# A change to a kernel

A Trainium2 kernel in raw Bass. Each change is traced through the code before it is run; then its result is given, and at the end why.

## The inputs

From the reference program:

~~~python
kernel_name = 'mk_lm_tower_d1_tok_ids1024_r4_ac8eb6'
~~~

The reference program's inputs, by name, type and shape:

~~~text
x: int32 [2, 2048]
L0_tok_emb: float32 [8000, 256]
L0_tok_wq: float32 [256, 256]
L0_tok_bq: float32 [256]
L0_tok_wk: float32 [256, 256]
L0_tok_bk: float32 [256]
L0_tok_wv: float32 [256, 256]
L0_tok_bv: float32 [256]
L0_tok_wo: float32 [256, 256]
L0_tok_bo: float32 [256]
L0_attn_f_in_w: float32 [1024, 256]
L0_attn_f_conv_w: float32 [512, 4]
L0_attn_f_conv_b: float32 [512]
L0_attn_f_xproj_w: float32 [48, 512]
L0_attn_f_dt_w: float32 [512, 16]
L0_attn_f_dt_b: float32 [512]
L0_attn_f_A_log: float32 [512, 16]
L0_attn_f_D: float32 [512]
L0_attn_f_out_w: float32 [256, 512]
L0_attn_b_in_w: float32 [1024, 256]
L0_attn_b_conv_w: float32 [512, 4]
L0_attn_b_conv_b: float32 [512]
L0_attn_b_xproj_w: float32 [48, 512]
L0_attn_b_dt_w: float32 [512, 16]
L0_attn_b_dt_b: float32 [512]
L0_attn_b_A_log: float32 [512, 16]
L0_attn_b_D: float32 [512]
L0_attn_b_out_w: float32 [256, 512]
L0_ffn_U1: float32 [256, 64]
L0_ffn_V1: float32 [64, 1024]
L0_ffn_b1: float32 [1024]
L0_ffn_U2: float32 [1024, 64]
L0_ffn_V2: float32 [64, 256]
L0_ffn_b2: float32 [256]
~~~

## The kernel

This version passes the check below. Parts that the changes do not touch are left out, as marked.

~~~python
import concourse.bass as bass
from concourse import mybir
from contextlib import ExitStack, contextmanager
import numpy as np
FP32 = mybir.dt.float32
F32R = mybir.dt.float32r
I32 = mybir.dt.int32
U32 = mybir.dt.uint32
ALU = mybir.AluOpType
ACT = mybir.ActivationFunctionType
AX = mybir.AxisListType
P = 128
B, S, D = 2, 2048, 256
T = B * S
VOCAB = 8000
H, DK = 16, 16
HG = 4
G = B * H // HG
HP = HG // 2
PARTS = 2
Q_PART = [0, 0, 1]
K_PART = [0, 1, 0]
KQ = DK * len(Q_PART)
KQM = KQ + PARTS
CH = 512
NC = S // CH
NT = S // P
KD = D // P
VW = 32
LN_EPS = 1e-5
DI, DS, DC, R = 512, 16, 4, 16
ND = DI // P
X_DT, X_B, X_C, X_DT2 = 0, 32, 64, 96
XPW = X_DT2 + R
FF, RK = 1024, 64
ONE = 1
@contextmanager
def semaphores(nc):
    taken = []
    def sem(name, start=ONE):
        taken.append(nc.alloc_semaphore(name=name))
        if start:
            nc.sync.sem_inc(taken[-1], start)
        return taken[-1]
    yield sem
    nc.clear_and_free_semaphores(taken)
    nc.all_engine_barrier()
def identity(pool, tile, cleared, done):
    pool.memset(tile, 0.0).then_inc(cleared, 1)
# ... lines 50 to 56 stand in the diff
        def pb(name, shape, dt):
            return ctx.enter_context(nc.psum_tensor(name, shape, dt))
        ident = sb("p_ident", [P, P], FP32)
        w_sb = [sb(f"p_w{n}", [P, KD, D], FP32) for n in "qkv"]
        b_col = [sb(f"p_b{n}", [P, KD], FP32) for n in "qk"]
        bv_row = sb("p_bv", [P, D], FP32)
        NI = T // P
        ids_i = sb("p_ids_i", [NI, P], I32)
        ids_f = sb("p_ids_f", [NI, 4, P], FP32)
        ids_t = sb("p_ids_t", [P, NI], U32)
        ids_c = sb("p_ids_c", [P, 2, 4], U32)
        rows = sb("p_rows", [P, 2, 4, D], FP32)
        hT = sb("p_hT", [P, 2, KD, CH], FP32)
        parts = [sb(f"p_parts{n}", [P, 2, PARTS, KD, CH], F32R) for n in "qk"]
        ps_t = pb("p_ps_t", [P, KD, CH], FP32)
        ps_qk = [pb(f"p_ps_{n}", [P, KD, CH], FP32) for n in "qk"]
        ps_v = pb("p_ps_v", [P, 4, D], FP32)
        ids_in = sem("ids_in")
        w_in = sem("w_in")
        cleared, ident_ok = sem("p_cleared"), sem("p_ident_ok")
        ids_step, ids_col, ids_ok = sem("ids_step"), sem("ids_col"), sem("ids_ok")
        ids_copied = sem("ids_copied")
        rows_in = [sem("rows_in0", 0), sem("rows_in1", 0)]
        rows_free = sem("rows_free")
        ht_ps, ht_ok = sem("ht_ps"), sem("ht_ok")
        mm_done = [sem("q_mm"), sem("k_mm")]
        v_mm, v_ok = sem("v_mm"), sem("v_ok")
# ... lines 84 to 89 stand in the diff
                    for buf in range(2):
                        yield b, j * 2 + buf, b * NC + j * 2 + buf, buf
        with nc.Block() as block:
            @block.sync
            def _(sp):
                sp.dma_start(ids_i[:, :], x.rearrange("b (n p) -> (b n) p", p=P)).then_inc(ids_in, 16)
                for w, src in zip(w_sb, weights):
                    sp.dma_start(w[:, :, :], src.rearrange("(k p) n -> p k n", p=P)).then_inc(w_in, 16)
                for bc, src in zip(b_col, biases):
# ... lines 99 to 110 stand in the diff
            @block.gpsimd
            def _(pool):
                identity(nc.gpsimd, ident[:, :], cleared, ident_ok)
                for b, c, n, buf in chunks(pool):
                    pool.wait_ge(rows_free, ONE + n + 1)
                    pool.wait_ge(ids_ok, ONE + 1)
                    nc.gpsimd.tensor_copy(ids_c[:, buf], ids_t[:, bass.ds(n * 4, 4)]).then_inc(ids_copied, 1)
                    pool.wait_ge(ids_copied, ONE + n + 1)
                    pool.nop(nofuse=True)
                    for t in range(4):
                        nc.gpsimd.indirect_dma_start(
                            rows[:, buf, t], None, emb,
                            bass.IndirectOffsetOnAxis(ids_c[:, buf, t:t + 1], 0)).then_inc(rows_in[buf], 16)
            @block.tensor
            def _(pe):
                pe.wait_ge(ident_ok, ONE + 1)
                pe.wait_ge(ids_step, ONE + 4)
                nc.tensor.transpose(ps_t[:, 0, 0:NI], ids_f[:, 3], ident[0:NI, 0:NI]).then_inc(ids_col, 1)
                pe.sem_inc(rows_free, 2)
                pe.wait_ge(ids_ok, ONE + 1)
                pe.wait_ge(w_in, ONE + 96)
                for b, c, n, buf in chunks(pe):
                    pe.wait_ge(rows_in[buf], (n - buf) * 32 + 64)
                    pe.wait_ge(ht_ok, ONE + n)
                    for t in range(4):
                        for k in range(KD):
                            last = nc.tensor.transpose(ps_t[:, k, t * P:(t + 1) * P],
                                                       rows[:, buf, t, k * P:(k + 1) * P], ident[:, :])
                            if t == 3 and k == KD - 1:
                                last.then_inc(ht_ps, 1)
                    pe.wait_ge(ht_ps, ONE + n + 1)
                    pe.sem_inc(rows_free, 1)
                    pe.wait_ge(ht_ok, ONE + n + 1)
                    for a in range(2):
                        pe.wait_ge(parts_ok[a], ONE + n)
                        for m in range(KD):
                            for k in range(KD):
                                last = nc.tensor.matmul(ps_qk[a][:, m], w_sb[a][:, k, m * P:(m + 1) * P],
                                                        hT[:, buf, k], start=k == 0, stop=k == KD - 1)
                        last.then_inc(mm_done[a], 1)
                    pe.wait_ge(v_ok, ONE + n)
                    for t in range(4):
                        for k in range(KD):
                            last = nc.tensor.matmul(ps_v[:, t], hT[:, buf, k, t * P:(t + 1) * P], w_sb[2][:, k],
                                                    start=k == 0, stop=k == KD - 1)
                    last.then_inc(v_mm, 1)
            @block.scalar
            def _(act):
                act.wait_ge(w_in, ONE + 96)
                for b, c, n, buf in chunks(act):
                    act.wait_ge(ht_ps, ONE + n + 1)
                    nc.scalar.activation(hT[:, buf], ps_t[:, :, :], ACT.Copy).then_inc(ht_ok, 1)
                    for a in range(2):
                        act.wait_ge(mm_done[a], ONE + n + 1)
                        act.wait_ge(stored[a][buf], ONE + (n - buf) * 8 * PARTS)
                        for m in range(KD):
                            nc.scalar.activation(parts[a][:, buf, 0, m], ps_qk[a][:, m], ACT.Identity,
                                                 bias=b_col[a][:, m:m + 1]).then_inc(high_ok[a], 1)
            @block.vector
            def _(dve):
                dve.wait_ge(ids_in, ONE + 16)
                nc.vector.tensor_copy(ids_f[:, 0], ids_i[:, :]).then_inc(ids_step, 1)
                dve.wait_ge(ids_step, ONE + 1)
                nc.vector.tensor_scalar(ids_f[:, 1], ids_f[:, 0], 0.0, float(VOCAB), ALU.is_lt, ALU.mult).then_inc(ids_step, 1)
                dve.wait_ge(ids_step, ONE + 2)
                nc.vector.tensor_tensor(ids_f[:, 2], ids_f[:, 0], ids_f[:, 1], ALU.add).then_inc(ids_step, 1)
                dve.wait_ge(ids_step, ONE + 3)
# ... lines 178 to 183 stand in the diff
                        for m in range(KD):
                            dve.wait_ge(high_ok[a], ONE + KD * n + m + 1)
                            last = nc.vector.scalar_tensor_tensor(
                                out=parts[a][:, buf, 1, m], in0=ps_qk[a][:, m], scalar=b_col[a][:, m:m + 1],
                                in1=parts[a][:, buf, 0, m].bitcast(FP32), op0=ALU.add, op1=ALU.subtract)
                        last.then_inc(parts_ok[a], 1)
                    dve.wait_ge(v_mm, ONE + n + 1)
                    for g in range(H // HG):
                        cols = slice(g * HG * DK, (g + 1) * HG * DK)
                        last = nc.vector.tensor_tensor(
                            v_all[:, bass.ds(b, 1), g, bass.ds(c * 4, 4)].rearrange("p b t d -> p (b t) d"),
# ... lines 195 to 209 stand in the diff
        NM = HG * NC
        BLK = NM * NC
        mx = sb("a_mx", [P, BLK], FP32)
        neg = sb("a_neg", [P, NM], FP32)
        neg_col = sb("a_neg_col", [NM, P], FP32)
        neg_rows = sb("a_neg_rows", [NM, PARTS, P], F32R)
        ps_s = pb("a_ps_s", [P, SR, CH], FP32)
        ps_m = pb("a_ps_m", [P, MR, CH], FP32)
        ps_o = pb("a_ps_o", [P, CH], FP32)
# ... lines 219 to 226 stand in the diff
        pv_done = sem("pv_done")
        o_copied = sem("o_copied")
        o_stored = sem("o_stored")
        m_scored = sem("m_scored")
        m_maxed = sem("m_maxed")
        neg_ok = sem("neg_ok")
        neg_h = sem("neg_h")
        neg_ps, neg_t, neg_in = sem("neg_ps"), sem("neg_t"), sem("neg_in")
        EARLY = 5
        ITEMS = HG * NT
        HEADS = [1, 0, 3, 2]
        NEG = 54
        OPS = 2 * (BLK // MR)
        FIRST_NEG = BLK + 8
        def slot(i):
            return i if i < NEG else i + 1
        def turned(i):
            return ps_s[:, slot(i) % SR]
        def maxed(r, b):
            return 2 * r + b // 2 + 1
        ps_n = ps_s[0:NM, NEG % SR, 0:P]
        def groups(eng, body):
            with eng.Fori(0, (G - 2) // 2) as i:
                for buf in range(2):
                    body(i * 2 + buf, buf, False)
            body(G - 2, 0, False)
            body(G - 1, 1, True)
        def groups_first(eng, body):
            body(0, 0, True, False)
            with eng.Fori(0, (G - 2) // 2) as i:
                body(i * 2 + 1, 1, False, False)
                body(i * 2 + 2, 0, False, False)
            body(G - 1, 1, False, True)
# ... lines 260 to 278 stand in the diff
                        for i in range(PARTS):
                            row = r * (P // 2) + KQ + i
                            dst = q_st[row:row + 1, buf, bass.ds(c, 1)].bitcast(FP32).rearrange("a c h (s n) -> a (c h s) n", n=P)
# ... lines 282 to 292 stand in the diff
                def store_out(g, c):
                    sp.wait_ge(o_copied, ONE + g * NC + c + 1)
                    for h in range(HG):
                        sp.dma_start(o_scr[bass.ds(g, 1), h, :, bass.ds(c * CH, CH)].rearrange("g r s -> (g r) s"),
                                     o_sb[h * VW:h * VW + DK + 1, :]).then_inc(o_stored, 16)
                def body(g, buf, last):
                    with sp.Fori(1, NC) as c:
                        store_neg(g * NC + c, buf, c)
                        store_out(g, c - 1)
                    if not last:
                        store_neg(g * NC + NC, 1 - buf, 0)
                    store_out(g, NC - 1)
                    if not last:
                        if not (isinstance(g, int) and g == G - 2):
                            sp.wait_ge(scored, ONE + (g + 1) * NC * ITEMS)
                            load(g + 2, buf)
                groups(sp, body)
                sp.wait_ge(o_stored, ONE + 16 * HG * G * NC)
            @block.gpsimd
            def _(pool):
                nc.gpsimd.memset(v_st[:, :, :, :, :], 0.0).then_inc(consts, 1)
                pool.wait_ge(consts, ONE + 1)
                nc.gpsimd.memset(v_st[:, :, :, :, DK:DK + 1], 1.0).then_inc(consts, 1)
                pool.wait_ge(consts, ONE + 2)
                identity(nc.gpsimd, ident32[:, :], a_cleared, ident32_ok)
                pool.wait_ge(ident32_ok, ONE + 1)
                for i, first in enumerate((P // 4, 3 * P // 4)):
                    nc.gpsimd.memset(k_st[first:first + P // 4, 1].bitcast(FP32), 1.0).then_inc(ones_ok, 1)
                    pool.wait_ge(ones_ok, ONE + i + 1)
                def stage_v(g, buf):
                    pool.nop(nofuse=True)
                    nc.gpsimd.tensor_copy(
                        v_st[:, buf, :, :, 0:DK],
                        v_all.rearrange("p b g t (h d) -> p (b g) t h d", d=DK)[:, bass.ds(g, 1)]
                        .rearrange("p g t h d -> p (g t) h d")).then_inc(v_staged, 1)
                def low(m):
                    pool.wait_ge(neg_h, ONE + m + 1)
                    pool.nop(nofuse=True)
                    nc.gpsimd.tensor_tensor(neg_rows[:, 1], neg_col[:, :], neg_rows[:, 0].bitcast(FP32), ALU.subtract).then_inc(neg_t, 1)
                stage_v(0, 0)
                low(0)
                def body(g, buf, last):
                    if not last:
                        pool.wait_ge(pv_done, ONE + g * NC * NT)
                        pool.nop(nofuse=True)
                        stage_v(g + 1, 1 - buf)
                    with pool.Fori(1, NC if last else NC + 1) as c:
                        low(g * NC + c)
                groups(pool, body)
            @block.tensor
            def _(pe):
# ... lines 344 to 347 left out
                def max_score(buf, c, i):
                    pair, st, tc, half = i // 32, i // 8 % 4, i // 2 % 4, i % 2
                    row = half * (P // 2)
                    nc.tensor.matmul(ps_m[:, i % MR], q_st[row:row + KQ, buf, c, pair, st * P:(st + 1) * P],
                                     k_st[row:row + KQ, buf, pair, tc * CH:(tc + 1) * CH],
                                     start=True, stop=True).then_inc(m_scored, 1)
                def max_blocks(m, buf, c, first, end, loads):
                    for i in range(first, end):
                        if i % 32 < 2 and loads is not None:
                            pe.wait_ge(loaded[buf][2 * (i // 32) + i % 2], ONE + loads)
# ... lines 358 to 371 left out
                def turned_score(buf, c, t, h):
                    row = h % 2 * (P // 2)
                    nc.tensor.matmul(turned(HG * t + HEADS.index(h)), k_st[row:row + KQM, buf, h // 2, t * P:(t + 1) * P],
                                     q_st[row:row + KQM, buf, c, h // 2], start=True, stop=True).then_inc(scored, 1)
                def values(buf, t, half):
                    cols = slice(half * CH // 2, (half + 1) * CH // 2)
                    for h in range(HG):
                        last = nc.tensor.matmul(ps_o[h * VW:(h + 1) * VW, cols], v_st[:, buf, t, h],
                                                probs[:, t % PR, h, cols], start=t == 0 and half == 0, stop=t == NT - 1 and half == 1)
                    if half:
                        last.then_inc(pv_done, 1)
                def chunk(g, buf, c, v_buf, first, second, with_neg):
                    e = g * NC + c
                    pe.wait_ge(neg_in, ONE + 32 * PARTS * (e + 1))
                    loads = 16 * len(Q_PART) * (g + (3 if buf else 2))
                    for t in range(NT):
                        block, ahead = (first, 1) if t + EARLY < NT else (second, 2)
                        for j in range(HG):
                            i = HG * t + j
                            m = (i + HG * EARLY) % BLK
# ... lines 392 to 394 left out
                            if block is not None:
                                m_buf, m_c = block
                                if m_buf != buf and m_c == 0 and m % 32 < 2:
                                    pe.wait_ge(loaded[m_buf][2 * (m // 32) + m % 2], ONE + loads)
# ... lines 399 to 401 left out
                            if block is not None:
                                max_score(m_buf, m_c, m)
                            if j % 2 and (t >= LAG or v_buf is not None):
                                if j == 1:
                                    pe.wait_ge(exped, ONE + e * ITEMS + HG * (t - LAG + 1))
                                if j == 1 and t == LAG:
                                    pe.wait_ge(o_copied, ONE + e)
                                values(v_buf if t < LAG else buf, (t - LAG) % NT, j // 2)
                pe.wait_ge(ident32_ok, ONE + 1)
                pe.wait_ge(consts, ONE + 2)
                loads = 16 * 2 * len(Q_PART)
                for item in range(BLK + HG * EARLY):
# ... lines 414 to 416 left out
                def body(g, buf, first, last):
# ... lines 418 to 420 left out
                    for c in range(NC):
                        chunk(g, buf, c, buf if c else None if first else 1 - buf, following[c + 1], following[c + 2],
                              following[c + 1] is not None)
                groups_first(pe, body)
                pe.wait_ge(exped, ONE + G * NC * ITEMS)
                for t in range(NT - LAG, NT):
                    for half in range(2):
                        values(1, t, half)
            @block.scalar
            def _(act):
                def copy_neg(m):
                    act.wait_ge(neg_ps, ONE + m + 1)
                    act.wait_ge(neg_in, ONE + 32 * PARTS * m)
                    nc.scalar.activation(neg_col[:, :], ps_n, ACT.Copy)
                    nc.scalar.activation(neg_rows[:, 0], ps_n, ACT.Copy).then_inc(neg_h, 1)
                def copy_out(e):
                    act.wait_ge(pv_done, ONE + NT * e)
                    act.wait_ge(o_stored, ONE + 16 * HG * (e - 1))
                    nc.scalar.activation(o_sb[:, :], ps_o[:, :], ACT.Copy).then_inc(o_copied, 1)
                def chunk(g, c, first, with_neg):
                    e = g * NC + c
                    for t in range(NT):
                        if t >= PR or not first:
                            act.wait_ge(pv_done, ONE + e * NT + t - PR + 1)
                        for j in range(HG):
                            i = HG * t + j
                            if i == NEG and with_neg:
                                copy_neg(e + 1)
                            act.wait_ge(scored, ONE + e * ITEMS + i + 1)
                            nc.scalar.activation(probs[:, t % PR, HEADS[j]], turned(i), ACT.Exp, scale=float(DK) ** -0.5).then_inc(exped, 1)
                            if t == LAG - 1 and j == HG - 1 and not first:
                                copy_out(e)
                copy_neg(0)
                def body(g, buf, first, last):
                    chunk(g, 0, first, True)
                    with act.Fori(1, NC - 1 if last else NC) as c:
                        chunk(g, c, False, True)
                    if last:
                        chunk(g, NC - 1, False, False)
                groups_first(act, body)
                copy_out(G * NC)
            @block.vector
            def _(dve):
                def maxima(m):
                    for r in range(BLK // MR):
                        for b, wide in ((0, 2), (2, 2)):
                            i = MR * r + b
                            dve.wait_ge(m_scored, ONE + m * BLK + i + wide)
                            if i == 0:
                                dve.wait_ge(neg_ok, ONE + m)
                            nc.vector.reduce_max(mx[:, i:i + wide], ps_m[:, b:b + wide], AX.X).then_inc(m_maxed, 1)
                    dve.wait_ge(m_maxed, ONE + (m + 1) * OPS)
# ... lines 473 to 480 stand in the diff
    step, mv_ok, std_ok, xn_ok = sems
    for t in range(4):
        last = nc.vector.bn_stats(stats[:, t], h[:, t])
    last.then_inc(step, 1)
    dve.wait_ge(step, ONE + 2 * n + 1)
    dve.nop(nofuse=True)
    for t in range(4):
        last = nc.vector.bn_aggr(mv[:, t], stats[:, t])
    last.then_inc(mv_ok, 1)
    dve.wait_ge(std_ok, ONE + n + 1)
    nc.vector.reciprocal(rstd, std).then_inc(step, 1)
    dve.wait_ge(step, ONE + 2 * n + 2)
    for t in range(4):
        last = nc.vector.tensor_scalar(xn[:, t], h[:, t], mv[:, t, 0:1], rstd[:, t:t + 1], ALU.subtract, ALU.mult)
    last.then_inc(xn_ok, 1)
def batch_chunks(eng):
    with eng.Fori(0, B) as b:
        with eng.Fori(0, NC // 2) as j:
            for buf in range(2):
                yield b, j * 2 + buf, b * NC + j * 2 + buf, buf
NX = 2
NA = 2
TILES = ND * DS
NTB = CH // P
NDA, NHS, NG, NBU = 9, 8, 5, 3
HB = DC - 1
LAG = 4
CQ = 2
CAP = 20.0
def attention_out_and_mamba(nc, sem, o_scr, wo, bo, h_scr, dirs, win_t, xp_t, dtw_t, xn_scr, y_scr, c_scr, kept, ow_t):
    with ExitStack() as ctx, ExitStack() as ctx_out, ExitStack() as ctx_steps:
        def sb(name, shape, dt, held=None):
            return (held or ctx).enter_context(nc.sbuf_tensor("m_" + name, shape, dt))
        def ob(name, shape, dt):
            return ctx_out.enter_context(nc.sbuf_tensor("o_" + name, shape, dt))
        def pb(name, shape, dt):
            return ctx.enter_context(nc.psum_tensor("m_" + name, shape, dt))
        def s_(name):
            return sem("m_" + name, 0)
        STEPS = 2 * B * NC
        LAST = STEPS * TILES
        def where(s):
            z, b, p = s // (B * NC), s // NC % B, s % NC
            return z, b, p, (NC - 1 - p if z else p)
        ident = sb("ident", [P, P], FP32)
        win, xn, xc = kept
        wxp = sb("wxp", [P, 2, ND, XPW], FP32)
        wdt = sb("wdt", [XPW, 2, DI], FP32)
# ... lines 529 to 549 left out
        pick = ob("pick", [P, B * H], FP32)
        spread = ob("spread", [P, B * H, DK], FP32)
# ... lines 552 to 570 left out
        stored, next_in = s_("stored"), s_("next_in")
# ... lines 572 to 582 left out
        PE_AT = {XH: (-12, -11), XH + 1: (-6, -5), XH + 2: (-4, -3), XH + 3: (-2, -1),
# ... lines 584 to 599 left out
        parts = {j: len(PE_AT[j]) for j in PE_AT}
# ... lines 601 to 610 left out
        CHUNKS = B * NC
# ... lines 612 to 618 left out
        def evacuated(eng, f):
            u, j = order[f]
            if CONV <= j < YT:
                eng.wait_ge(conved, u * ND + j - CONV + 1)
            elif DELTA <= j < Z:
                eng.wait_ge(delta_ok, u * ND + j - DELTA + 1)
            else:
                eng.wait_ge(taken, takes[u, j])
# ... lines 627 to 651 left out
        def fill(s, j, part):
# ... lines 653 to 655 left out
            first, final = part == 0, part == parts[j] - 1
            if f >= NA and first:
                evacuated(nc.tensor, f - NA)
            if j < CONV:
                if j == XH and first:
                    nc.tensor.wait_ge(xn_in[q], 16 * (s // 2 + 1))
                    nc.tensor.wait_ge(win_x, 16 * (z + 1))
                last = nc.tensor.matmul(bank, win[:, part, j * P:(j + 1) * P], xn[:, q, part], start=first, stop=final)
            elif Z <= j < DUT:
                tb = j - Z
                if first:
                    nc.tensor.wait_ge(win_z, 16 * (z + 1))
                last = nc.tensor.matmul(bank, xn[:, q, part, tb * P:(tb + 1) * P], win[:, part, DI:2 * DI], start=first, stop=final)
# ... lines 669 to 673 left out
            elif j < YT:
                dt = j - CONV
                if dt == 0 and first:
                    nc.tensor.wait_ge(taps_ok, z + 1)
                    nc.tensor.wait_ge(taken, takes[s, XH + ND - 1])
                back = part + 1
                start = HB + back if z else HB - back
                last = nc.tensor.matmul(bank, taps[:, z, dt, DC - 1 - back], xh[:, dt, start:start + CH], start=first, stop=final)
            elif j == PROJ:
                if first:
                    nc.tensor.wait_ge(x_ok, s + 1)
                last = nc.tensor.matmul(bank[0:XPW], wxp[:, z, part], xc[:, q, part], start=first, stop=final)
# ... lines 686 to 690 left out
            elif j < Z:
                dt = j - DELTA
                rows = slice(X_DT2, X_DT2 + R) if dt % 2 else slice(X_DT, X_DT + R)
                last = nc.tensor.matmul(bank, wdt[rows, z, dt * P:(dt + 1) * P], proj[rows, q], start=True, stop=True)
# ... lines 695 to 702 left out
        def take(s, j):
# ... lines 704 to 719 left out
            elif j < PROJ:
                if j == YT and s > 2:
                    nc.scalar.wait_ge(stored, 16 * (s - 2))
# ... lines 723 to 787 left out
        def load_constants():
            load_win_x(0)
            load_win_z(0)
            for z, w in enumerate(dirs):
# ... lines 792 to 797 left out
                for first in (X_DT, X_DT2):
                    nc.sync.dma_start(wdt[first:first + R, z], dtw_t[z]).then_inc(w_in, 16)
# ... lines 800 to 805 left out
        with nc.Block() as block:
            @block.sync
            def _(sp):
                sp.dma_start(o_w[:, :, :], wo.rearrange("(k p) n -> p k n", p=P)).then_inc(ow_in, 16)
                sp.dma_start(o_bias[:, :], bo.partition_broadcast(P)).then_inc(ow_in, 16)
                heads = P // DK
                for n in range(CHUNKS):
# ... lines 813 to 815 left out
                    for m in range(KD):
                        src = o_scr.rearrange("(b g) h r s -> b (g h) r s", b=B)[b, m * heads:(m + 1) * heads, :, c * CH:(c + 1) * CH]
                        sp.dma_start(o_in[:, buf, m], src[:, 0:DK]).then_inc(in_ok[buf], 16)
# ... lines 819 to 829 left out
            def _(pe):
# ... lines 831 to 837 left out
                def spread_inverse(n):
                    b, c = n // NC, n % NC
                    rows = slice(c * B * H, (c + 1) * B * H)
                    heads = P // DK
                    for m in range(KD):
                        first = b * H + m * heads
                        last = nc.tensor.matmul(ps_i[:, m], spread[rows, first:first + heads].rearrange("p h d -> p (h d)"), sums[rows, :],
# ... lines 845 to 868 left out
            def _(act):
                rows = B * H
                for q in range(NC):
                    act.dma_start(sums[q * rows:(q + 1) * rows, :],
                                  o_scr[:, :, DK, q * CH:(q + 1) * CH].rearrange("g h s -> (g h) s")).then_inc(sums_in, 16)
# ... lines 874 to 899 left out
            def _(dve):
# ... lines 901 to 917 left out
                nc.vector.reduce_max(pick[:, :], ident.rearrange("p (c n) -> p n c", n=B * H), AX.X).then_inc(pick_ok, 1)
                dve.wait_ge(pick_ok, ONE + 1)
                nc.vector.tensor_copy(spread[:, :, :], pick[:, :, None].to_broadcast([P, B * H, DK])).then_inc(spread_ok, 1)
# ... lines 921 to 938 left out
        with nc.Block() as block:
            @block.sync
            def _(sp):
# ... lines 942 to 948 left out
                def store_y(s):
                    z, b, p, c = where(s)
                    sp.wait_ge(taken, takes[s + 2, YT + ND - 1])
                    sp.dma_start(y_scr[z][b, :, c * CH:(c + 1) * CH].rearrange("(k p) s -> p k s", p=P), ysb[:, :]).then_inc(stored, 16)
                def load_next():
# ... lines 954 to 957 left out
                    sp.wait_ge(stored, 16 * (STEPS - NC))
# ... lines 959 to 982 left out
                sp.wait_ge(stored, 16 * STEPS)
                sp.wait_ge(next_in, 16 * 4)
            @block.gpsimd
            def _(pool):
                for dts in DU_AT.values():
                    make_du(0, dts)
                for t in range(LAST):
# ... lines 990 to 1000 left out
                    if i == ND - 1 and p < NC - 1:
                        first = t % NHS - (ND - 1)
                        nc.gpsimd.tensor_copy(carry[:, n, :], hs[:, first:first + ND, 0 if z else CH - 1]).then_inc(carry_ok, 1)
# ... lines 1004 to 1010 left out
            def _(pe):
# ... lines 1012 to 1040 left out
                for u, j in order:
                    for part in range(parts[j]):
                        if (u - 1) * TILES + PE_AT[j][part] < 0:
                            fill(u, j, part)
                for t in range(LAST + LAG):
# ... lines 1046 to 1049 left out
                    if t < LAST:
                        for part in range(DC):
                            for u, j in due({j: k[part] for j, k in PE_AT.items() if part < len(k)}, t):
                                if (u, j) in number:
                                    fill(u, j, part)
# ... lines 1055 to 1132 left out
def mamba_out_and_ffn(nc, sem, y_scr, kept, h_scr, u1, v1, b1, u2, v2, b2, out):
# ... lines 1134 to 1136 left out
    with ExitStack() as ctx:
        def sb(name, shape, dt):
            return ctx.enter_context(nc.sbuf_tensor("ffn_" + name, shape, dt))
# ... lines 1140 to 1177 left out
        stored = [s_("stored0"), s_("stored1")]
        def chunks(eng, body):
            with eng.Fori(0, NCH // 2 - 1) as i:
                for buf in range(2):
                    body(2 * i + buf, buf, 2)
            body(NCH - 2, 0, 1)
            body(NCH - 1, 1, 0)
        with nc.Block() as block:
            @block.sync
            def _(sp):
                def load(n):
                    b, c, buf = n // NC, n % NC, n % 2
                    if n > 2:
                        sp.wait_ge(h_ps[1], 2 + n - 1)
                    for z in range(2):
                        sp.dma_start(y[:, buf, z * ND:(z + 1) * ND],
                                     y_scr[z, b, :, c * CH:(c + 1) * CH].rearrange("(k p) s -> p k s", p=P)).then_inc(y_in[buf], 16)
                    if n >= 2:
                        sp.wait_ge(hb_ok, 2 + n - 1)
                    sp.dma_start(h[:, buf], h_scr[n * 4:n * 4 + 4].rearrange("t p d -> p t d")).then_inc(y_in[buf], 16)
                def store(n):
                    sp.wait_ge(res_ok, ONE + n + 1)
                    sp.dma_start(out[n * 4:n * 4 + 4].rearrange("t p d -> p t d"), res[:, n % 2]).then_inc(stored[n % 2], 16)
                sp.dma_start(h[:, 0], h_scr[0:4].rearrange("t p d -> p t d")).then_inc(h_in, 16)
                for n in range(1, 3):
                    load(n)
                for n in range(NCH):
                    if n + 3 < NCH:
                        load(n + 3)
                    store(n)
                for buf in range(2):
                    sp.wait_ge(stored[buf], ONE + 16 * NCH // 2)
# ... lines 1210 to 1214 left out
            def _(pe):
                def project(n, buf, t, first=False):
                    half = t // 2
                    if t % 2 == 0:
                        if not first:
                            pe.wait_ge(y_in[buf], ONE + (n - buf) * 24 + 48 * buf)
                        pe.wait_ge(h_ok[half], ONE + n)
                    for k in range(NY):
                        turned = y_first[k // ND][:, k % ND, t * P:(t + 1) * P] if first else y[:, buf, k, t * P:(t + 1) * P]
# ... lines 1224 to 1233 left out
                def body(n, buf, left):
# ... lines 1235 to 1243 left out
                    def up(pair):
                        if pair == 1:
                            pe.wait_ge(res_ok, ONE + n)
                        for half in range(2):
                            m, rows = 2 * pair + half, slice(half * RK, (half + 1) * RK)
                            if m >= 4:
                                pe.wait_ge(g_ok, ONE + n * NF + m - 3)
                            nc.tensor.matmul(ps_g[:, m % 4], wv1[rows, m * P:(m + 1) * P], pt[rows, :], start=True, stop=True
                                             ).then_inc(g_ps, 1)
                    def down(pair):
                        pe.wait_ge(g_ok, ONE + n * NF + 2 * pair + 2)
                        for half in range(2):
                            k = 2 * pair + half
                            last = nc.tensor.matmul(ps_pq[half * RK:(half + 1) * RK, :], wu2[:, k], hid[:, buf, k],
                                                    start=pair == 0, stop=pair == NF // 2 - 1)
# ... lines 1259 to 1284 left out
                chunks(pe, body)
            @block.scalar
            def _(act):
# ... lines 1288 to 1320 left out
                chunks(act, body)
            @block.vector
            def _(dve):
                def first_half(n, buf, first=False):
                    dve.wait_ge(h_ps[0], ONE + n + 1)
                    if first:
# ... lines 1327 to 1332 left out
                        last = nc.vector.bn_stats(stats[:, t], h[:, buf, t])
                    last.then_inc(stat_ok, 1)
                def second_half(n, buf):
                    dve.wait_ge(h_ps[1], 2 + n + 1)
                    nc.vector.tensor_tensor(h[:, buf, 2:4], ps_h[:, 2:4], h[:, buf, 2:4], ALU.add).then_inc(h_ok[1], 1)
                    dve.wait_ge(h_ok[1], ONE + n + 1)
                    for t in range(2, 4):
                        last = nc.vector.bn_stats(stats[:, t], h[:, buf, t])
                    last.then_inc(stat_ok, 1)
                    dve.wait_ge(stat_ok, ONE + 2 * n + 2)
                    dve.nop(nofuse=True)
                    for t in range(4):
                        last = nc.vector.bn_aggr(mv[:, t], stats[:, t])
                    last.then_inc(mv_ok, 1)
                    dve.wait_ge(std_ok, ONE + n + 1)
                    nc.vector.reciprocal(rstd[:, :], std[:, :]).then_inc(step, 1)
                    dve.wait_ge(step, ONE + n + 1)
                    for t in range(4):
                        last = nc.vector.tensor_scalar(xn[:, buf, t], h[:, buf, t], mv[:, t, 0:1], rstd[:, t:t + 1],
                                                       ALU.subtract, ALU.mult)
                    last.then_inc(xn_ok, 1)
                    dve.wait_ge(stored[buf], ONE + (n - buf) * 8)
                    nc.vector.tensor_tensor(res[:, buf], h[:, buf], bias2[:, None, :].to_broadcast([P, 4, D]),
                                            ALU.add).then_inc(hb_ok, 1)
                def finish(n, buf):
                    dve.wait_ge(hb_ok, 2 + n + 1)
                    dve.wait_ge(o_ps, ONE + n + 1)
                    nc.vector.tensor_tensor(res[:, buf], ps_o, res[:, buf], ALU.add).then_inc(res_ok, 1)
                def body(n, buf, left):
                    if left >= 1:
                        second_half(n + 1, 1 - buf)
                    if left >= 2:
                        first_half(n + 2, buf)
                    finish(n, buf)
                dve.wait_ge(w_in, ONE + 9 * 16)
                first_half(0, 0, True)
                second_half(0, 0)
                first_half(1, 1)
                chunks(dve, body)
def lm_tower(nc, a, out):
    def scratch(name, shape, dt):
        return nc.dram_tensor(name, shape, dt, kind="Internal").ap()
    q_scr = scratch("q_scr", [PARTS, B, D, S], FP32)
    k_scr = scratch("k_scr", [PARTS, B, D, S], FP32)
    o_scr = scratch("o_scr", [G, HG, DK + 1, S], FP32)
    h_scr = scratch("h_scr", [T // P, P, D], FP32)
    xn_scr = scratch("xn_scr", [B, D, S], FP32)
    y_scr = scratch("y_scr", [2, B, DI, S], FP32)
    c_scr = scratch("c_scr", [2, DS, CH], FP32)
# ... lines 1382 to 1393 stand in the diff
        with semaphores(nc) as sem:
            attention_out_and_mamba(nc, sem, o_scr, a["L0_tok_wo"], a["L0_tok_bo"], h_scr,
                                    dirs, win_t, xp_t, dtw_t, xn_scr, y_scr, c_scr, kept, ow_t)
        with semaphores(nc) as sem:
            mamba_out_and_ffn(nc, sem, y_scr, kept, h_scr, a["L0_ffn_U1"], a["L0_ffn_V1"], a["L0_ffn_b1"],
                              a["L0_ffn_U2"], a["L0_ffn_V2"], a["L0_ffn_b2"],
                              out.rearrange("b (t p) d -> (b t) p d", p=P))
def laid_out(name, value):
    if name.endswith("_in_w") or name.endswith("_dt_w"):
        return value.T
    if name.endswith("_xproj_w"):
        rows = np.zeros((XPW, DI), value.dtype)
        for first, part in ((X_DT, slice(0, R)), (X_DT2, slice(0, R)), (X_B, slice(R, R + DS)), (X_C, slice(R + DS, R + 2 * DS))):
            rows[first:first + part.stop - part.start] = value[part]
        return rows.T.reshape(ND, P, XPW).transpose(1, 0, 2)
    if name.endswith("_out_w"):
        return value.T.reshape(ND, P, D).transpose(1, 0, 2)
    return value
def kernel(**inputs):
    import concourse.bacc as bacc
    from concourse.bass_utils import run_bass_kernel_spmd
    nc = bacc.Bacc("TRN2", target_bir_lowering=False, num_devices=1)
    arrays, args = {}, {}
    for name, value in inputs.items():
        value = np.ascontiguousarray(laid_out(name, np.asarray(value)))
        arrays[f"in_{name}_dram"] = value
        args[name] = nc.dram_tensor(f"in_{name}_dram", value.shape, mybir.dt.from_np(value.dtype), kind="ExternalInput").ap()
    out = nc.dram_tensor("out_0_dram", (B, S, D), FP32, kind="ExternalOutput").ap()
    lm_tower(nc, args, out)
    result = run_bass_kernel_spmd(nc, [arrays], core_ids=[0])
    return result.results[0]["out_0_dram"]
~~~

## The check

Each version is built for the chip and then run in the instruction-level simulator with its race detector on. The run must end, and the outputs must be finite and agree with the reference within bounds. A version can fail by a data race, a semaphore race, a deadlock, NaN or inf, wrong values, a read of memory that it has not written, or a refusal by the build. The simulator fills memory that was never written with NaN and refuses most reads of bytes that still belong to an earlier tile.

## Change 1, to the kernel above

~~~diff
--- before.py
+++ after.py
@@ -50,7 +50,7 @@
     pool.wait_ge(cleared, ONE + 1)
     pool.affine_select(out=tile, in_=tile, compare_op=ALU.not_equal, fill=1.0, base=0,
                        pattern=[[-1, tile.shape[1]]], channel_multiplier=1).then_inc(done, 1)
-def embed_and_project(nc, sem, x, emb, weights, biases, q_scr, k_scr, v_all):
+def embed_and_project(nc, sem, x, emb, weights, biases, q_scr, k_scr, v_all, k_st, q_st):
     with ExitStack() as ctx:
         def sb(name, shape, dt):
             return ctx.enter_context(nc.sbuf_tensor(name, shape, dt))
@@ -84,6 +84,7 @@
         high_ok = [sem("q_high"), sem("k_high")]
         parts_ok = [sem("q_parts"), sem("k_parts")]
         stored = [[sem(f"{n}_stored{p}") for p in range(2)] for n in "qk"]
+        ones_first, first_in = sem("ones_first"), sem("first_in", 0)
         def chunks(eng):
             with eng.Fori(0, B) as b:
                 with eng.Fori(0, NC // 2) as j:
@@ -99,12 +100,23 @@
                     sp.dma_start(bc[:, :], src.rearrange("(k p) -> p k", p=P),
                                  allow_slow_non_contiguous=True).then_inc(w_in, 16)
                 sp.dma_start(bv_row[:, :], biases[2].partition_broadcast(P)).then_inc(w_in, 16)
-                for b, c, n, buf in chunks(sp):
+                def store(b, c, n, buf):
                     for a, scr in enumerate((q_scr, k_scr)):
                         sp.wait_ge(parts_ok[a], ONE + n + 1)
                         for i in range(PARTS):
-                            dst = scr[i, bass.ds(b, 1), :, bass.ds(c * CH, CH)].rearrange("b (k p) s -> p (b k) s", p=P)
+                            dst = scr[i, b, :, bass.ds(c * CH, CH)].rearrange("(k p) s -> p k s", p=P)
                             sp.dma_start(dst, parts[a][:, buf, i].bitcast(FP32)).then_inc(stored[a][buf], 16)
+                for b in range(B):
+                    with sp.Fori(0, NC // 2) as j:
+                        for buf in range(2):
+                            store(b, j * 2 + buf, b * NC + j * 2 + buf, buf)
+                    if b == 0:
+                        for a in range(2):
+                            for buf in range(2):
+                                sp.wait_ge(stored[a][buf], ONE + 16 * PARTS * NC // 2)
+                        sp.wait_ge(ones_first, ONE + 2)
+                        load_group(sp, k_st, q_st, k_scr, q_scr, 0, 0, [first_in] * HG)
+                sp.wait_ge(first_in, 16 * 2 * len(Q_PART) * HG)
                 for a in range(2):
                     for buf in range(2):
                         sp.wait_ge(stored[a][buf], ONE + 16 * PARTS * B * NC // 2)
@@ -178,6 +190,8 @@
                 nc.vector.tensor_scalar(ids_f[:, 3], ids_f[:, 2], float(VOCAB - 1), 0.0, ALU.min, ALU.max).then_inc(ids_step, 1)
                 dve.wait_ge(ids_col, ONE + 1)
                 nc.vector.tensor_copy(ids_t[:, :], ps_t[:, 0, 0:NI]).then_inc(ids_ok, 1)
+                for first in (P // 4, 3 * P // 4):
+                    nc.vector.memset(k_st[first:first + P // 4, 0].bitcast(FP32), 1.0).then_inc(ones_first, 1)
                 dve.wait_ge(w_in, ONE + 96)
                 for b, c, n, buf in chunks(dve):
                     for a in range(2):
@@ -195,15 +209,25 @@
                             ps_v[:, :, cols],
                             bv_row[:, None, cols].to_broadcast([P, 4, HG * DK]), ALU.add)
                     last.then_inc(v_ok, 1)
-def attention(nc, sem, q_scr, k_scr, v_all, o_scr):
+def load_group(eng, k_st, q_st, k_scr, q_scr, g, buf, done):
+    for h in range(HG):
+        first, pair = h % 2 * (P // 2), h // 2
+        for stack, scr, part in ((k_st, k_scr, K_PART), (q_st, q_scr, Q_PART)):
+            src = scr.rearrange("a b (g h d) s -> a (b g) h d s", h=HG, d=DK)
+            for i in range(len(part)):
+                rows = src[part[i], bass.ds(g, 1), h].rearrange("g d s -> (g d) s")
+                dst = stack[first + i * DK:first + (i + 1) * DK, buf].bitcast(FP32)
+                if stack is k_st:
+                    eng.dma_start(dst[:, pair], rows).then_inc(done[h], 16)
+                else:
+                    eng.dma_start(dst[:, :, pair], rows.rearrange("d (c s) -> d c s", s=CH)).then_inc(done[h], 16)
+def attention(nc, sem, q_scr, k_scr, v_all, k_st, q_st, o_scr):
     with ExitStack() as ctx:
         def sb(name, shape, dt):
             return ctx.enter_context(nc.sbuf_tensor(name, shape, dt))
         def pb(name, shape, dt):
             return ctx.enter_context(nc.psum_tensor(name, shape, dt))
         SR, MR, PR, LAG = 3, 4, 4, 2
-        k_st = sb("a_k", [P, 2, HP, S], F32R)
-        q_st = sb("a_q", [P, 2, NC, HP, CH], F32R)
         v_st = sb("a_v", [P, 2, NT, HG, VW], FP32)
         probs = sb("a_probs", [P, PR, HG, CH], FP32)
         o_sb = sb("a_o", [P, CH], FP32)
@@ -219,8 +243,8 @@
         ident32 = sb("a_ident32", [P, P], FP32)
         a_cleared, ident32_ok = sem("a_cleared"), sem("a_ident32_ok")
         consts = sem("a_consts")
-        ones_first, ones_ok = sem("ones_first"), sem("ones_ok")
-        loaded = [[sem(f"loaded{p}{h}") for h in range(HG)] for p in range(2)]
+        ones_ok = sem("ones_ok")
+        loaded = [[sem(f"loaded{p}{h}", ONE + (1 - p) * 32 * len(Q_PART)) for h in range(HG)] for p in range(2)]
         v_staged = sem("v_staged")
         scored = sem("scored")
         exped = sem("exped")
@@ -260,19 +284,8 @@
         with nc.Block() as block:
             @block.sync
             def _(sp):
-                def load(g, buf, heads=range(HG), parts=range(len(Q_PART))):
-                    for h in heads:
-                        first, pair = h % 2 * (P // 2), h // 2
-                        for stack, scr, part in ((k_st, k_scr, K_PART), (q_st, q_scr, Q_PART)):
-                            src = scr.rearrange("a b (g h d) s -> a (b g) h d s", h=HG, d=DK)
-                            for i in parts:
-                                rows = src[part[i], bass.ds(g, 1), h].rearrange("g d s -> (g d) s")
-                                dst = stack[first + i * DK:first + (i + 1) * DK, buf].bitcast(FP32)
-                                if stack is k_st:
-                                    sp.dma_start(dst[:, pair], rows).then_inc(loaded[buf][h], 16)
-                                else:
-                                    sp.dma_start(dst[:, :, pair], rows.rearrange("d (c s) -> d c s", s=CH)
-                                                 ).then_inc(loaded[buf][h], 16)
+                def load(g, buf):
+                    load_group(sp, k_st, q_st, k_scr, q_scr, g, buf, loaded[buf])
                 def store_neg(m, buf, c):
                     sp.wait_ge(neg_t, ONE + m + 1)
                     for r in range(2):
@@ -282,11 +295,6 @@
                             sp.dma_start(dst, neg_rows[r * NM // 2:(r + 1) * NM // 2, i].bitcast(FP32)).then_inc(neg_in, 16)
                     sp.wait_ge(neg_in, ONE + 32 * PARTS * (m + 1))
                     sp.nop(nofuse=True)
-                first_parts, last_part = range(len(Q_PART) - 1), [len(Q_PART) - 1]
-                load(0, 0, [0, 1], first_parts)
-                sp.wait_ge(ones_first, ONE + 2)
-                load(0, 0, [0, 1], last_part)
-                load(0, 0, range(2, HG))
                 store_neg(0, 0, 0)
                 sp.wait_ge(ones_ok, ONE + 2)
                 load(1, 1)
@@ -473,8 +481,6 @@
                     dve.wait_ge(neg_ps, ONE + m)
                     nc.vector.reduce_max(neg.rearrange("p (r a) -> p a r", r=2), mx.rearrange("p (a t r) -> p a r t", t=NC, r=2),
                                          AX.X, negate=True).then_inc(neg_ok, 1)
-                for first in (P // 4, 3 * P // 4):
-                    nc.vector.memset(k_st[first:first + P // 4, 0].bitcast(FP32), 1.0).then_inc(ones_first, 1)
                 with dve.Fori(0, G * NC) as m:
                     maxima(m)
 def normalize(nc, dve, h, stats, mv, std, rstd, xn, sems, n):
@@ -1382,12 +1388,13 @@
     names = ("in_w", "conv_w", "conv_b", "xproj_w", "dt_w", "dt_b", "A_log", "D", "out_w")
     dirs = [{n: a[f"L0_attn_{z}_{n}"] for n in names} for z in "fb"]
     win_t, xp_t, dtw_t, ow_t = ([w[n] for w in dirs] for n in ("in_w", "xproj_w", "dt_w", "out_w"))
-    with nc.sbuf_tensor("v_all", [P, B, H // HG, NT, HG * DK], FP32) as v_all:
+    with nc.sbuf_tensor("v_all", [P, B, H // HG, NT, HG * DK], FP32) as v_all, \
+            nc.sbuf_tensor("a_k", [P, 2, HP, S], F32R) as k_st, nc.sbuf_tensor("a_q", [P, 2, NC, HP, CH], F32R) as q_st:
         with semaphores(nc) as sem:
             embed_and_project(nc, sem, a["x"], a["L0_tok_emb"], [a[f"L0_tok_w{n}"] for n in "qkv"],
-                              [a[f"L0_tok_b{n}"] for n in "qkv"], q_scr, k_scr, v_all)
+                              [a[f"L0_tok_b{n}"] for n in "qkv"], q_scr, k_scr, v_all, k_st, q_st)
         with semaphores(nc) as sem:
-            attention(nc, sem, q_scr, k_scr, v_all, o_scr)
+            attention(nc, sem, q_scr, k_scr, v_all, k_st, q_st, o_scr)
     with nc.sbuf_tensor("m_win", [P, KD, 2 * DI], FP32) as win, nc.sbuf_tensor("m_xn", [P, 2, KD, CH], FP32) as xn, \
             nc.sbuf_tensor("m_xc", [P, 2, ND, CH], FP32) as xc:
         kept = (win, xn, xc)
~~~

### Trace

1. The hunks, in the diff's order.
- Signature: `embed_and_project` gains `k_st`, `q_st`.
- New semaphores `ones_first` (start 1) and `first_in` (start 0).
- SP of the first block: the store loop becomes a Python loop over `b` with one `Fori` each; `dst` indexes `scr[i, b, ...]`; after `b == 0` come waits on `stored` and `ones_first`, then `load_group` of group 0 into buffer 0; a final wait on `first_in`.
- DVE of the first block: two memsets of `k_st[..., 0]`, incrementing `ones_first`.
- New `load_group`; `attention` no longer allocates `k_st`, `q_st`.
- `ones_first` leaves `attention`; `loaded[p][h]` gets a start value that depends on `p`.
- `load` calls `load_group`.
- The three prologue loads and the `ones_first` wait leave the attention SP.
- The memsets leave the attention DVE.
- `lm_tower` allocates `a_k`, `a_q` beside `v_all` and passes them to both phases.

2. SBUF space. Does the first phase still fit with two more tensors live? `a_k` is 2·2·2048·4 = 32768 bytes per partition, `a_q` is 2·4·2·512·4 = 32768, `v_all` is 2·4·16·64·4 = 32768. First-phase tensors: `ident` 512, `w_sb` 6144, `b_col` 16, `bv_row` 1024, `ids_i` 512, `ids_f` 2048, `ids_t` 128, `ids_c` 32, `rows` 8192, `hT` 8192, `parts` 2·16384. These add to 59568. With the three outer tensors the total is 157872 bytes, about 154 KiB. The Trainium skill, "SBUF — State Buffer", gives about 208 KiB usable per partition. The attention phase holds the same tensors as before. No PSUM tensor is added.

3. The store loop. `n = b * NC + j * 2 + buf` is the formula of `chunks`: 0, 1, 2, 3 for `b = 0`, then 4 to 7. `scr[i, b, :, ds]` has shape [256, 512], and `"(k p) s -> p k s"` gives [128, 2, 512], the shape of `parts[a][:, buf, i]`. Each `store` adds 16·PARTS = 32 to `stored[a][buf]`. ACT's wait `ONE + (n - buf) * 8 * PARTS` and the closing wait `ONE + 16 * PARTS * B * NC // 2` = 129 (four chunks per buffer, 32 each) meet the same increments as before.

4. DRAM order for the early load. Can `load_group` read `q_scr`/`k_scr` before batch 0 has landed? The wait is `ONE + 16 * PARTS * NC // 2`; precedence gives (16·2·4)//2 = 64, so 65. Buffer 0 carries chunks 0 and 2, buffer 1 chunks 1 and 3: 2·32 = 64 each. SP itself issues these stores and has issued none of batch 1 at that point, so 65 is reached only by all of batch 0's stores. The Trainium skill, "DMA: Bandwidth & Descriptors", warns that DMAs sharing a semaphore can fill each other's count; here the value waited for is the total of everything issued, which that hazard cannot fake. The source `src[part[i], ds(0, 1), h]` under `"a b (g h d) s -> a (b g) h d s"` is batch 0, rows 0 to 63 of D, all of S, parts 0 and 1. All of it was written by chunks 0 to 3. The batch 1 stores that run alongside touch `scr[i, 1]` only.

5. Progress of SP at that point. The waits need only SP's own DMAs and the DVE memsets. DVE issues those after `wait_ge(ids_col, ONE + 1)` and before its chunk loop, so they depend on no store. ACT's wait for chunk 4 is `ONE + 64` = 65 on `stored[a][0]`, the same total. No cycle forms.

6. Memset against DMA on `k_st`. The memsets cover partitions 32–63 and 96–127 of buffer 0. The loads write partitions `first + i * DK`: 0–47 for even heads, 64–111 for odd heads. The `i = 2` rows, 32–47 and 96–111, overlap the memsets, and the DMA must come second. `ones_first` goes 1, 2, 3, one increment on each memset, and `sp.wait_ge(ones_first, ONE + 2)` waits for 3 before any load. Rows 48, 49, 112 and 113, read by `turned_score` through `row:row + KQM`, keep 1.0. The memset text is moved unchanged: VectorE, SBUF, quadrant-aligned starts, FP32 view. Its neighbours are the `ids_t` copy before it and the chunk loop after it; neither touches `k_st`, and `k_st` is allocated before the block, so no earlier tensor owns those bytes.

7. `first_in`. `load_group` issues 4 heads × 2 stacks × 3 parts = 24 DMAs, each adding 16: 384. The wait is `16 * 2 * len(Q_PART) * HG` = 16·2·3·4 = 384 from a start of 0. It is the only wait and the full total. It precedes the end of the block, `clear_and_free_semaphores` and `all_engine_barrier`, so group 0 is in SBUF before any attention instruction.

8. Start values of `loaded`. `(1 - p) * 32 * len(Q_PART)` is 96 for `p = 0` and 0 for `p = 1`. One load adds 2·3·16 = 96 per head, so `loaded[0][h]` starts at 97, the value the removed loads left. PE's prologue has `loads = 16 * 2 * 3` = 96 and waits for 97, met at once, with the data covered by step 7. In `chunk`, `loads = 48 * (g + (3 if buf else 2))`:
- g = 0: 96 on `loaded[1]`, met by `load(1, 1)`, 1 + 96.
- g = 1: 192 on `loaded[0]`; 97 plus `load(2, 0)` gives 193.
- g = 2: 192 on `loaded[1]`, after `load(3, 1)`.
- g = 5: 384 on `loaded[0]`; 97 plus groups 2, 4, 6 gives 385.
- g = 6: 384 on `loaded[1]`, groups 1, 3, 5, 7.
Every count matches. The helper raises the start with `nc.sync.sem_inc(taken[-1], start)`; 97 is a new amount for it, and the Trainium skill does not say what amount that instruction accepts. Other engines are placed after these increments by whatever already orders the start value 1; an engine that arrived early would see 0 and block on its `wait_ge`.

9. Waits removed from attention. `sp.wait_ge(ones_first, ONE + 2)` ordered memset before load, and through `loaded` also memset before PE's reads; both now lie behind the barrier. `store_neg(0, 0, 0)` is SP's first act: it writes `q_st` rows `r * 64 + 48 + i`, which the loads (rows 0–47, 64–111) never write, and it keeps its own `neg_t` wait. `load(1, 1)` keeps `ones_ok`. The DVE loop `maxima` starts on its `m_scored` wait. Lines 344–347, 358–371, 392–394, 399–401, 414–416 and 418–420 of the PE body are left out; the diff removes the attention `ones_first` and alters none of them.

10. `load_group` as used by `load`. `done[h]` is `loaded[buf][h]`, the engine is `sp`, and the heads and parts ranges equal the old defaults. Groups 1 to 7 load as they did, groups 2 to 7 behind `scored` for buffer reuse.

11. Weighing. No fault follows from the printed lines. The riskiest new access is the early read of `q_scr`/`k_scr` together with the write over memset rows of `k_st`; the `stored` waits at 65 and `sp.wait_ge(ones_first, ONE + 2)` close them, and `first_in` at 384 closes the hand-over. The open item is the builder's treatment of the start value 97, which no printed line shows to be refused. The version is expected to pass.

Verdict before the run: it passes the check (chance of passing: 85 in 100).

### Result

The version failed with a semaphore race.

~~~text
SemaphoreRace: DVE (I-11917) waits for semaphore $118 m_scored >= 3, which can be met by SP (I-627) (incremented it to 1), PE (I-1349) (incremented it to 2), PE (I-1351) (incremented it to 3) and also by PE (I-1349) (incremented it to 2), PE (I-1351) (incremented it to 3), PE (I-1352) (incremented it to 4), PE (I-1353) (incremented it to 5): on hardware the wait may pass after either.
~~~

## Trying a fix

The message says that DVE's wait for `m_scored` >= 3 has two ways to pass: SP's start increment plus PE I-1349 and I-1351, or PE increments I-1349, I-1351, I-1352 and I-1353 without SP's. So SP's start increment is not ordered before PE's matmuls. Before the change, PE's wait for `loaded[0][h]` at 97 needed six DMAs that SP issued after all its start increments. Now `sem(f"loaded{p}{h}", ...)` supplies 97 at creation, and `m_scored` is created later, so PE may pass `loaded` and increment `m_scored` first. Step 8 trusted the ordering of start value 1. A repair must let PE past `loaded[0]` only after every start increment. Starting all `loaded` at ONE and adding 96 at the head of attention's SP block does that for every semaphore created after `loaded`, with no change to counts.

~~~diff
--- before.py
+++ after.py
@@ -245,5 +245,5 @@
         consts = sem("a_consts")
         ones_ok = sem("ones_ok")
-        loaded = [[sem(f"loaded{p}{h}", ONE + (1 - p) * 32 * len(Q_PART)) for h in range(HG)] for p in range(2)]
+        loaded = [[sem(f"loaded{p}{h}") for h in range(HG)] for p in range(2)]
         v_staged = sem("v_staged")
         scored = sem("scored")
@@ -296,4 +296,6 @@
                     sp.wait_ge(neg_in, ONE + 32 * PARTS * (m + 1))
                     sp.nop(nofuse=True)
+                for h in range(HG):
+                    sp.sem_inc(loaded[0][h], 32 * len(Q_PART))
                 store_neg(0, 0, 0)
                 sp.wait_ge(ones_ok, ONE + 2)
~~~

SP now adds the 96 after all start increments in its own order, and PE's wait at 97 cannot pass on the start of 1. PE's `m_scored` increments therefore follow SP's. The later totals 193 and 385 on `loaded[0]` are unchanged, no memory is added, and SP waits for nothing before the four increments, so no deadlock arises. What remains is that PE's left-out prologue likely takes these waits first, and that another fault may have been hidden. Chance of passing: 88 in 100.

The patched version passed the check.

The run confirms that this order satisfies the check (simulator only, no chip run). The patch cures the fault: the wait at 97 again needs an SP increment issued after `m_scored`'s start, and the early load stays. PE's prologue is partly left out, so the place of this wait in it cannot be read; the pass supports that the wait comes before the increments that raced, since the patch changes only when `loaded[0]` reaches 97. "A repair must let PE past `loaded[0]` only after every start increment" is too strong: the message asks for `m_scored`'s start only, not for `ones_ok`'s, for example.

## Why change 1 failed

The message objects to a wait that two sets of increments can meet. An increment that the wait did not count and that could stand in for one that it counted must be ordered after the wait or after all the increments that it counted. `sem`, through `nc.sync.sem_inc`, makes a start value one more increment, and PE's third increment of `m_scored` follows PE's first two but nothing places it after SP's. Before the change, the DMAs of `load(0, 0, ...)`, which PE's wait at 97 needed, came behind SP's start increments and carried that order.

For this wait only the checker objects: both sets contain the first two PE increments, so a late start value delays DVE and never releases it early.

The trace in hindsight. Step 8 went wrong: "Other engines are placed after these increments by whatever already orders the start value 1; an engine that arrived early would see 0 and block on its `wait_ge`." It assumed an ordering without naming the line, and considered early waiters only, not early incrementers. The printed `semaphores` helper has no barrier between the `sem_inc` calls and the block. The same step noted that PE's wait for 97 is "met at once" and did not ask what else that wait had ordered.

Step 9 listed the removed `ones_first` wait but missed the edge carried by the removed loads. Step 11's "No fault follows from the printed lines" is false: the printed diff removes the loads that carried the order, and the printed helper puts nothing in their place. Steps 8 and 11 held the amount 97 to be the open item; the failing version was built and ran with it, and the patched version reaches the same total with 1 and then 96, so the moment of the increment decided. The space sum, the 65, the 384 and the `loaded` totals recount correctly.

To carry over. When a wait once met by an engine's real work is instead met by a preset start value, check what else that wait ordered. Where start values are increments issued by SP, and an engine's own increments could meet a wait without the start value, it is enough that the increment that could stand in for the start value is ordered after that semaphore's start increment or after the wait itself. Pool's first memset, `.then_inc(consts, 1)`, is not ordered after the start increment of `consts` and need not be, because Pool then stops at `pool.wait_ge(consts, ONE + 1)`, which one Pool increment cannot meet alone.
